# A change to a kernel

A Trainium2 kernel in raw Bass. Each change is traced through the code before it is run; then its result is given, and at the end why.

## The inputs

From the reference program:

~~~python
kernel_name = 'mk_gnn_preln_d2_gnn_r32_a035f3'
~~~

The reference program's inputs, by name, type and shape:

~~~text
x: float32 [50000, 128]
src: int32 [50000]
dst: int32 [50000]
edge_attr_50: float32 [50000, 50]
edge_weight: float32 [50000]
L1_gnn_We1: float32 [50, 128]
L1_gnn_be1: float32 [128]
L1_gnn_We2: float32 [128, 128]
L1_gnn_be2: float32 [128]
L1_gnn_Wn1: float32 [128, 128]
L1_gnn_bn1: float32 [128]
L1_gnn_Wn2: float32 [128, 128]
L1_gnn_bn2: float32 [128]
~~~

## The kernel

This version passes the check below. Parts that the changes do not touch are left out, as marked.

~~~python
import concourse.bass as bass
from concourse import mybir
from contextlib import ExitStack
ALU = mybir.AluOpType
ACT = mybir.ActivationFunctionType
F32 = mybir.dt.float32
F16 = mybir.dt.float16
BF16 = mybir.dt.bfloat16
I32 = mybir.dt.int32
N = 50000
D = 128
DE = 50
P = 128
Q = 32
T = N // P
TAIL = N - P * T
K = 10
NG = T // K
PAIRS = K // 2
RING = 8
ACT_K = 2
PACE = {1: 3, 2: 1}
AHEAD = {1: 4}
DEEP = 16
ZW = 132
# ... lines 26 to 28 left out
RSQRT_STEPS = 1 + 4 * NEWTON
# ... lines 30 to 34 left out
        self.eng, self.sem, self.start, self.n, self.waited = None, sem, 0, 0, waited
    def link(self, instruction, scalar=False):
        instruction.then_inc(self.sem, 1)
        self.n += 1
        self.eng.wait_ge(self.sem, self.start + self.n)
        if self.waited and scalar:
            self.eng.sem_inc(self.waited, 1)
    def enter(self, i, per_turn, first=0):
        self.before = self.start + self.n - first * per_turn
        self.start, self.n, self.per_turn = i * per_turn + self.before, 0, per_turn
    def leave(self, turns):
        assert self.n == self.per_turn, (self.n, self.per_turn)
        self.start, self.n = self.before + turns * self.per_turn, 0
def build(nc, x, src, dst, src_by_tile, dst_by_tile, attr_t, edge_weight, we1, be1, we2, be2, wn1, bn1, wn2, bn2, out):
    main = P * T
    with ExitStack() as ctx:
        def sb(name, shape, dt=F32):
            return ctx.enter_context(nc.sbuf_tensor(name, shape, dt))
        def sem(name):
            return ctx.enter_context(nc.semaphore(name))
        g_table = nc.dram_tensor("g_table", (N, D), F32).ap()
        z_table = nc.dram_tensor("z_table", (N + P, ZW), F32).ap()
        m_table = nc.dram_tensor("m_table", (N + P, D), F32).ap()
# ... lines 58 to 63 left out
        eps_d_all = sb("eps_d_all", [P, T + 1])
        ident = sb("ident", [P, P])
        before = sb("before", [P, 3 * P])
        spare_row = sb("spare_row", [P, 1])
        zeros = sb("zeros", [P, K * D])
        w1e, w2e, w1n, w2n = sb("w1e", [DE, D]), sb("w2e", [D, D]), sb("w1n", [D, D]), sb("w2n", [D, D])
        b1e, b1n = sb("b1e", [D, 1]), sb("b1n", [D, 1])
        b2e, b2n = sb("b2e", [3 * Q, D]), sb("b2n", [P, D])
# ... lines 72 to 74 left out
        steps, pool_steps = Steps(sem("dve_steps")), Steps(sem("pool_steps"), pool_waited)
# ... lines 76 to 104 left out
        ln_steps = 5 + RSQRT_STEPS
        def pairs(tiles):
            return [range(j, min(j + 2, tiles)) for j in range(0, tiles, 2)]
        def size(g):
            if isinstance(g, int) and g >= NG:
                return (1, TAIL) if g == NG else (0, 0)
            return K, P
        def node_groups(eng, group, steps=None, per_group=0):
# ... lines 113 to 121 left out
        class LayernormNodes:
            def __init__(self, stack, name, table, eps_d, dis, ahead):
                def buf(name_, shape):
                    return stack.enter_context(nc.sbuf_tensor(name_ + name, shape, F32))
                def flag(name_):
                    return stack.enter_context(nc.semaphore(name_ + name))
# ... lines 128 to 133 left out
            def load(self, sp, g, i, b, tiles, n):
                sp.dma_start(self.rows[0:n, b, 0:tiles, :], node_rows(self.table, g, tiles)).then_inc(self.rows_in[b], 16)
# ... lines 136 to 140 left out
            def norm(self, to, b, js, n):
                for j in js:
                    at = b * K + j
                    last = nc.scalar.activation(to[0:n, b, j, :], self.rows[0:n, b, j, 0:D], ACT.Relu,
                                                scale=self.coef[0:n, 0, at:at + 1], bias=self.coef[0:n, 1, at:at + 1])
                return last
            def coefficients(self, e, steps, g, b, slot, many, tiles, n, stage="both"):
# ... lines 148 to 165 left out
                    pair_of_groups(b, 0, b, stage if b < self.ahead else "both")
# ... lines 167 to 169 left out
                        pair_of_groups(i * RING + b, i, b, "both")
# ... lines 171 to 173 left out
                    pair_of_groups(i * RING + at, i, at, "both")
# ... lines 175 to 181 left out
        def node_rows(table, g, tiles):
            if tiles == 1:
                return table[main:N, :].rearrange("(t p) d -> p t d", t=1)
            return rows(table)[:, bass.ds(g * K, K), :]
# ... lines 186 to 188 left out
        with ExitStack() as ph:
            hot_q = ph.enter_context(nc.sbuf_tensor("hot_q", [P, 3, P, K], BF16))
            hot_r = ph.enter_context(nc.sbuf_tensor("hot_r", [P, 3, K, T + 1], BF16))
            iota_q = ph.enter_context(nc.sbuf_tensor("iota_q", [P, P, K], F16))
            q_short = ph.enter_context(nc.sbuf_tensor("q_short", [P, T + 1], F16))
            iota_r = ph.enter_context(nc.sbuf_tensor("iota_r", [P, T + 1], F16))
# ... lines 195 to 199 left out
            r_now = ph.enter_context(nc.sbuf_tensor("r_now1", [P, 3, K], F32))
            deg = ph.enter_context(nc.psum_tensor("deg", [P, 512], F32))
# ... lines 202 to 204 left out
            squares = ph.enter_context(nc.sbuf_tensor("squares", [P, ACT_K, T + 1], BF16))
# ... lines 206 to 213 left out
            def _(sp):
# ... lines 215 to 228 left out
                for b, (table, at, n) in enumerate(((z_table, N, P // 2), (z_table, N + P // 2, P // 2),
                                                    (m_table, main, TAIL // 2), (m_table, main + TAIL // 2, TAIL // 2))):
                    sp.dma_start(table[at:at + n, :], zeros[0:n, 0:table.shape[1]]).then_inc(stored[b], 16)
                for b in range(4, RING):
                    sp.dma_start(m_table[N + b:N + b + 1, :], zeros[0:1, 0:D]).then_inc(stored[b], 16)
            @block.gpsimd
            def _(pool):
# ... lines 236 to 242 left out
                               allow_small_or_imprecise_dtypes=True).then_inc(consts_set, 1)
                nc.gpsimd.memset(zeros[:, :], 0.0).then_inc(consts_set, 1)
                nc.gpsimd.memset(before[:, :], 1.0).then_inc(consts_set, 1)
                nc.gpsimd.memset(ident[:, :], 0.0).then_inc(consts_set, 1)
                pool.wait_ge(consts_set, 6)
# ... lines 248 to 254 stand in the diff
                pool.wait_ge(weights_in, 16 * 8)
                pool_steps.link(nc.gpsimd.tensor_copy(rest[:, :], b2e[:, :]))
                for quadrant in range(3):
                    pool_steps.link(nc.gpsimd.tensor_copy(b2e_terms[:, 0:D], rest[:, :]))
# ... lines 259 to 267 left out
            def _(dve):
# ... lines 269 to 294 left out
                with dve.Fori(0, NG // 3) as i:
                    for b in range(3):
# ... lines 297 to 303 left out
                        for j in range(K - ACT_K):
                            last = nc.vector.tensor_scalar(hot_r[:, b, j, :], iota_r[:, :], r_now[:, b, j:j + 1], None,
# ... lines 306 to 359 left out
        with ExitStack() as ph:
            def buf(name, shape, dt=F32):
                return ph.enter_context(nc.sbuf_tensor(name, shape, dt))
            def flag(name):
                return ph.enter_context(nc.semaphore(name))
# ... lines 365 to 371 left out
            def _(sp):
                def group(g, i, b, tiles, n):
                    sp.wait_ge(z_ready, g + 1)
                    if to := node_group_ahead(g, i, b, RING):
                        nodes_1.load(sp, *to)
                    sp.dma_start(node_rows(g_table, g, tiles), gt[0:n, b, 0:tiles, :]).then_inc(stored[b], 16)
                    sp.dma_start(node_rows(z_table[0:N, :], g, tiles), zt[0:n, b, 0:tiles, :]).then_inc(stored[b], 16)
# ... lines 379 to 386 left out
            def _(dve):
# ... lines 388 to 390 left out
                def group(g, i, b, tiles, n):
                    if to := node_group_ahead(g, i, b, AHEAD[1]):
                        nodes_1.stats(dve, *to[:3], range(to[3]), to[4]).then_inc(nodes_1.stats_ready, 1)
                    dve.wait_ge(stored[b], i * 32 + 16)
                    nc.vector.tensor_copy(zt[0:n, b, 0:tiles, D], d_all[0:n, bass.ds(g * K, tiles)])
                    steps.link(nc.vector.tensor_copy(s_now[0:n, b, 0:tiles], s_all[0:n, bass.ds(g * K, tiles)]))
                    dve.wait_ge(g_ready, g + 1)
                    for j in range(tiles):
                        last = nc.vector.scalar_tensor_tensor(
                            out=zt[0:n, b, j, 0:D], in0=xt[0:n, b, j, :], scalar=s_now[0:n, b, j:j + 1],
                            in1=gt[0:n, b, j, :], op0=ALU.mult, op1=ALU.add)
                    last.then_inc(z_ready, 1)
                node_groups(dve, group, steps, 1)
            @block.gpsimd
            def _(pool):
                nodes_1.pool_program(pool, "shift")
            @block.scalar
            def _(act):
                def group(g, i, b, tiles, n):
                    act.wait_ge(nodes_1.coef_ready, g + 1)
                    act.wait_ge(stored[b], i * 32 + 16)
                    nodes_1.norm(gt, b, range(tiles), n).then_inc(g_ready, 1)
                node_groups(act, group)
        def edge_layer(layer):
            mlp = layer == 2
            table, width, gather_i = (z_table, ZW, src_i) if mlp else (g_table, D, dst_i)
            key_f, keys_by_tile = (dst_f, dst_by_tile) if mlp else (src_f, src_by_tile)
            sums_table, sum_width = (m_table, D) if mlp else (z_table, ZW)
# ... lines 419 to 426 stand in the diff
                sums = buf("sums", [P, 2, K, sum_width])
# ... lines 428 to 438 stand in the diff
                gathered = [[flag(f"gathered{b}_{k}") for k in range(1 if mlp else PAIRS)] for b in range(2)]
                compared = flag("compared")
                rows_picked = flag("rows_picked")
                summed = flag("summed")
                sums_ready = flag("sums_ready")
                sums_added = flag("sums_added")
                added = flag("added")
                waited = flag("waited")
                if mlp:
                    ea = buf("ea", [DE, 2, K * P])
                    hidden = buf("hidden", [P, 2, 2 * P])
                    normed = buf("normed", [P, 2, K, D])
                    message = buf("message", [P, 2, 2, D])
                    st, small = buf("st", [P, 2 * K, 6]), buf("small", [P, 4, 2 * K])
                    coef, eps_d = buf("coef", [P, 2, 2, 2 * K]), buf("eps_d", [P, 2 * K])
                    zr, un = buf("zr", [P, 2, K, ZW]), buf("un", [P, 2, K, D])
# ... lines 455 to 484 stand in the diff
                        return (1, TAIL) if g == NG else (0, 0)
                    return K, P
                def pair_ahead(g, i, b, k, m):
# ... lines 488 to 493 stand in the diff
                        def edges(k, pair):
                            return (slice(2 * k * P, 2 * k * P + len(pair) * n),
                                    bass.ds(g * (K * P) + 2 * k * P, len(pair) * n))
                        for k, pair in enumerate(pairs(tiles)):
                            held, at = edges(k, pair)
                            sp.wait_ge(added, g * PAIRS + (k + PACE[layer]))
                            sp.sem_inc(waited, 1)
                            sp.wait_ge(compared, g * PAIRS + (k + 1))
                            sp.sem_inc(waited, 1)
                            sp.dma_start(spread[:, b, held],
                                         keys_by_tile[at].partition_broadcast(P)).then_inc(spread_in[b], 16)
                            if not mlp and tiles == K:
                                sp.dma_start(rows(m_table)[:, bass.ds(g * K + 2 * k, 2), :],
# ... lines 507 to 515 stand in the diff
                                held, at = edges(k, pair)
# ... lines 517 to 534 stand in the diff
                    pool.sem_inc(added, 3 * PAIRS - 1)
                    at = N + (P // 2 if mlp else 0)
                    pool.dma_start(m_table[at:at + P // 2, :], zeros[0:P // 2, 0:D]).then_inc(sums_added, 16)
                    def gather(b, j, n):
# ... lines 539 to 542 left out
                    def group(g, i, b, tiles, n):
                        ahead, ahead_n = size(g + look)
                        to = b if mlp else 1 - b
                        for k, pair in enumerate(pairs(tiles)):
# ... lines 547 to 560 left out
                            pool.wait_ge(sums_ready, g * PAIRS + (k + 3))
                            pool.sem_inc(waited, 1)
                            for j in pair:
                                pool.indirect_dma_start(
                                    sums_table[:, :], bass.IndirectOffsetOnAxis(sums_at[0:n, b, j:j + 1], axis=0),
                                    sums[0:n, b, j, :], None, compute_op=ALU.add).then_inc(sums_added, 16)
# ... lines 567 to 571 left out
                    pool.wait_ge(sums_added, 16 * (T + 2))
                @block.vector
                def _(dve):
                    steps.eng = dve
# ... lines 576 to 581 stand in the diff
                    def stage_keys(g, i, b, tiles, n):
                        cols = bass.ds(g * K, tiles)
                        if not mlp:
                            nc.vector.tensor_copy(weight[0:n, b, 0:tiles], ew[0:n, cols])
                        steps.link(nc.vector.tensor_copy(key[0:n, b, 0:tiles], key_f[0:n, cols]))
                        dve.wait_ge(spread_in[b], i * 16 * PAIRS + 16 * len(pairs(tiles)))
                        dve.wait_ge(summed, g * PAIRS + 1)
                    def compare(g, b, k, tiles, n):
                        dve.wait_ge(compared, g * PAIRS + (k + PAIRS))
                        for m, j in enumerate(pairs(tiles)[k]):
                            others = n if tiles == 1 else (m + 1) * P
# ... lines 593 to 605 stand in the diff
                    def pick_rows(g, b, tiles, n):
                        dve.wait_ge(compared, g * PAIRS + (len(pairs(tiles)) + PAIRS + 1))
# ... lines 608 to 623 stand in the diff
                            last = nc.vector.bn_stats(st[0:n, j, :], got[0:n, b, j, 0:D])
                        steps.link(last)
                        layernorm_coefficients(nc.vector, steps, n, both, eps_d[0:n, 0:both], None, st, small,
# ... lines 627 to 640 stand in the diff
                            dve.wait_ge(normed_ready, g + 1)
                        dve.wait_ge(filter_ready, p + 3)
                        dve.wait_ge(summed, p + PAIRS)
                        nc.vector.tensor_tensor(
                            message[0:n, (b + k) % 2, 0:len(pair), :], normed[0:n, b, pair[0]:pair[-1] + 1, :],
                            filter_p[(b + k) % 2][0:n, 0:len(pair) * D].rearrange("p (j d) -> p j d", d=D),
                            ALU.mult).then_inc(message_ready, 1)
                    def group(g, i, b, tiles, n):
                        nxt, nxt_n = size(g + 1)
                        if size(g + 2)[0]:
                            if not mlp:
                                for got_in in gathered[b]:
                                    dve.wait_ge(got_in, i * 32 + 32)
                            stage_indices(g + 2, b, *size(g + 2))
                        if nxt:
                            dve.wait_ge(rows_picked, g + 1)
                            stage_keys(g + 1, i + b, 1 - b, nxt, nxt_n)
                        for k in range(PAIRS):
                            if mlp and k < len(pairs(tiles)):
# ... lines 660 to 665 stand in the diff
                                norm(g + 1, i + b, 1 - b, nxt, nxt_n)
                        if nxt:
                            pick_rows(g + 1, 1 - b, nxt, nxt_n)
                    for g in range(2):
                        stage_indices(g, g, K, P)
                    stage_keys(0, 0, 0, K, P)
                    for k in range(PAIRS):
# ... lines 673 to 685 stand in the diff
                        for b in range(2):
# ... lines 687 to 704 stand in the diff
                        act.wait_ge(hid_summed, p + (PAIRS + 2))
                        act.wait_ge(filter_ready, p + 1)
                        nc.scalar.activation(hidden[:, (b + k) % 2, 0:len(pair) * n],
                                             hidden_p[(b + k) % 2][:, 0:len(pair) * n], ACT.Silu,
                                             bias=b1e[:, 0:1]).then_inc(hid_ready, 1)
                    def group(g, i, b, tiles, n):
                        for k, pair in enumerate(pairs(tiles)):
                            p = g * PAIRS + k
# ... lines 713 to 729 stand in the diff
                    pe.sem_inc(summed, PAIRS + 1)
# ... lines 731 to 736 stand in the diff
                        pe.wait_ge(hid_ready, p + 1)
                        cols = len(pair) * n
                        nc.tensor.matmul(hidden_p[(b + k) % 2][:, 0:cols], w1e[:, :],
                                         ea[:, b, 2 * k * P:2 * k * P + cols],
                                         start=True, stop=True).then_inc(hid_summed, 1)
                    def make_filter(p, g, i, b, k, pair, n):
                        bank_ = filter_p[(b + k) % 2]
                        pe.wait_ge(message_ready, p + 1)
                        nc.tensor.matmul(bank_[0:n, 0:len(pair) * D], first_rows[:, 0:n], b2e_terms[:, 0:len(pair) * D],
                                         start=True, stop=False, skip_group_check=True)
                        pe.wait_ge(hid_ready, p + 3)
                        for m in range(len(pair)):
                            last = nc.tensor.matmul(bank_[0:n, m * D:(m + 1) * D],
                                                    hidden[:, (b + k) % 2, m * n:(m + 1) * n], w2e[:, :],
                                                    start=False, stop=(m == len(pair) - 1), skip_group_check=True)
                        last.then_inc(filter_ready, 1)
# ... lines 753 to 771 stand in the diff
                                nc.tensor.matmul(bank_[:, 0:D], same_[:, P:2 * P], data[1], start=False, stop=True)
                                last = nc.tensor.matmul(bank_[:, D:2 * D], same_[:, 2 * P:3 * P], data[1],
                                                        start=True, stop=True)
                            last.then_inc(summed, 1)
# ... lines 776 to 782 left out
        uo = sb("uo", [P, DEEP, K, D])
        u_in = [sem(f"u_in{slot}") for slot in range(DEEP)]
        edge_layer(2)
        with ExitStack() as ph:
            def buf(name, shape, dt=F32):
                return ph.enter_context(nc.sbuf_tensor(name, shape, dt))
            def flag(name):
                return ph.enter_context(nc.semaphore(name))
# ... lines 791 to 900 stand in the diff
                            last = nc.tensor.matmul(bank_[0:n, m * D:(m + 1) * D],
                                                    hidden[:, (b + k) % 2, m * n:(m + 1) * n], w2n[:, :],
# ... lines 903 to 910 stand in the diff
def kernel(**inputs):
    import numpy as np
    import concourse.bacc as bacc
    from concourse.bass_utils import run_bass_kernel_spmd
# ... lines 915 to 930 left out
~~~

## The check

Each version is built for the chip and then run in the instruction-level simulator with its race detector on. The run must end, and the outputs must be finite and agree with the reference within bounds. A version can fail by a data race, a semaphore race, a deadlock, NaN or inf, wrong values, a read of memory that it has not written, or a refusal by the build. The simulator fills memory that was never written with NaN and refuses most reads of bytes that still belong to an earlier tile.

## Change 1, to the kernel above

~~~diff
--- before.py
+++ after.py
@@ -248,7 +248,7 @@
                 nc.gpsimd.affine_select(out=ident[:, :], in_=ident[:, :], compare_op=ALU.not_equal, fill=1.0, base=0,
                                         pattern=[[-1, P]], channel_multiplier=1).then_inc(consts_set, 1)
                 for at in (0, 2 * P):
-                    nc.gpsimd.affine_select(out=before[:, at:at + P], in_=before[:, at:at + P], compare_op=ALU.is_gt,
+                    nc.gpsimd.affine_select(out=before[:, at:at + P], in_=before[:, at:at + P], compare_op=ALU.is_ge,
                                             fill=0.0, base=0, pattern=[[-1, P]],
                                             channel_multiplier=1).then_inc(consts_set, 1)
                 pool_steps.eng = pool
@@ -419,8 +419,9 @@
             with ExitStack() as ph:
                 def buf(name, shape, dt=F32):
                     return ph.enter_context(nc.sbuf_tensor(f"{name}_{layer}", shape, dt))
-                def bank(name):
-                    return ph.enter_context(nc.psum_tensor(f"{name}_{layer}", [P, 2 * P], F32))
+                def halves(name):
+                    whole = ph.enter_context(nc.psum_tensor(f"{name}_{layer}", [P, 4 * P], F32))
+                    return [whole[:, 0:2 * P], whole[:, 2 * P:4 * P]]
                 def flag(name):
                     return ph.enter_context(nc.semaphore(f"{name}_{layer}"))
                 got = buf("got", [P, 2, K, width])
@@ -428,11 +429,10 @@
                 spread = buf("spread", [P, 2, K * P], I32)
                 same = buf("same", [P, 2, PAIRS, 3 * P])
                 dup = buf("dup", [P, K])
-                junk = buf("junk", [P, 2, 3 * P], BF16)
                 gather_at, sums_at = buf("gather_at", [P, 2, K], I32), buf("sums_at", [P, 2, K], I32)
                 key, weight = buf("key", [P, 2, K]), buf("weight", [P, 2, K])
                 detour = buf("detour", [P, K])
-                pair_sums = [bank(f"pair_sums{b}") for b in range(2)]
+                pair_sums = halves("pair_sums")
                 indices_staged = flag("indices_staged")
                 spread_in = [flag(f"spread_in{b}") for b in range(2)]
                 look = 2 if mlp else 1
@@ -455,30 +455,35 @@
                     r_now = buf("r_now", [P, 2, K])
                     rows_in = [flag(f"rows_in{b}") for b in range(2)]
                     u_normed, u_ready = flag("u_normed"), flag("u_ready")
+                    un_banks = [ph.enter_context(nc.psum_tensor(f"un_p{m}", [P, 4 * D], F32)) for m in range(3)]
+                    un_p = [un_banks[j // 4][:, j % 4 * D:j % 4 * D + D] for j in range(K)]
+                    turned_sums = buf("turned_sums", [P, 2, 2 * P])
+                    weighed_p = halves("weighed_p")
+                    turned_ready, weighed = flag("turned_ready"), flag("weighed")
                     u_stored = [flag(f"u_stored{b}") for b in range(2)]
-                    hidden_p = [bank(f"hidden_p{b}") for b in range(2)]
-                    filter_p = [bank(f"filter_p{b}") for b in range(2)]
+                    hidden_p, filter_p = halves("hidden_p"), halves("filter_p")
                     ea_in = [flag(f"ea_in{b}") for b in range(2)]
                     hid_summed = flag("hid_summed")
                     hid_ready = flag("hid_ready")
                     filter_ready, message_ready = flag("filter_ready"), flag("message_ready")
                     coef_ready, normed_ready = flag("coef_ready"), flag("normed_ready")
                 else:
+                    junk = buf("junk", [P, 2, 3 * P], BF16)
                     cleared, fill_set = flag("cleared"), flag("fill_set")
                 block = ph.enter_context(nc.Block())
                 def pairs(tiles):
                     return [range(j, min(j + 2, tiles)) for j in range(0, tiles, 2)]
-                def groups(eng, group, per_turn=None, first=0):
+                def groups(eng, group, per_turn=None, first=0, last=NG // 2 - 1):
                     for g in range(2 * first):
                         group(g, g // 2, g % 2, K, P)
-                    with eng.Fori(first, NG // 2 - 1) as i:
+                    with eng.Fori(first, last) as i:
                         if per_turn is not None:
                             steps.enter(i, per_turn)
                         for b in range(2):
                             group(i * 2 + b, i, b, K, P)
                     if per_turn is not None:
-                        steps.leave(NG // 2 - 1)
-                    for g in range(NG - 3, NG + 1):
+                        steps.leave(last)
+                    for g in range(2 * last, NG + 1):
                         group(g, g // 2, g % 2, *size(g))
                 def size(g):
                     if isinstance(g, int) and g >= NG:
@@ -488,6 +493,12 @@
                     g, i, b, k = (g + 1, i + b, 1 - b, k + m - PAIRS) if k + m >= PAIRS else (g, i, b, k + m)
                     tiles, n = size(g)
                     return (g * PAIRS + k, g, i, b, k, pairs(tiles)[k], n) if k < len(pairs(tiles)) else None
+                def keep_u(sp, g, b):
+                    if isinstance(g, int) and NG - DEEP <= g < NG:
+                        sp.dma_start(uo[:, g - (NG - DEEP), :, :], un[:, b, :, :]).then_inc(u_stored[b], 16)
+                    else:
+                        tiles, n = size(g)
+                        sp.dma_start(node_rows(g_table, g, tiles), un[0:n, b, 0:tiles, :]).then_inc(u_stored[b], 16)
                 @block.sync
                 def _(sp):
                     def group(g, i, b, tiles, n):
@@ -507,9 +518,9 @@
                                              zeros[:, 0:2 * D].rearrange("p (k d) -> p k d", d=D)).then_inc(cleared, 16)
                         if mlp:
                             if not isinstance(g, int) or g >= 2:
-                                sp.wait_ge(u_ready, g - 1)
+                                sp.wait_ge(u_ready, g)
                                 sp.sem_inc(waited, 1)
-                                sp.dma_start(node_rows(g_table, g - 2, K), un[:, b, :, :]).then_inc(u_stored[b], 16)
+                                keep_u(sp, g - 2, b)
                             sp.dma_start(zr[0:n, b, 0:tiles, :], node_rows(z_table[0:N, :], g, tiles)
                                          ).then_inc(rows_in[b], 16)
                             for k, pair in enumerate(pairs(tiles)):
@@ -517,18 +528,15 @@
                                 sp.wait_ge(hid_summed, g * PAIRS + (k + 1))
                                 sp.sem_inc(waited, 1)
                                 sp.dma_start(ea[:, b, held], attr_t[:, at]).then_inc(ea_in[b], 16)
-                    groups(sp, group, first=1 if mlp else 0)
                     if mlp:
+                        groups(sp, group, first=1, last=(NG - DEEP) // 2)
                         for g in (NG - 1, NG):
-                            sp.wait_ge(u_ready, g + 1)
-                            n = size(g)[1]
-                            sp.dma_start(node_rows(g_table, g, size(g)[0]), un[0:n, g % 2, 0:size(g)[0], :]
-                                         ).then_inc(u_stored[g % 2], 16)
+                            sp.wait_ge(u_ready, g + 2)
+                            keep_u(sp, g, g % 2)
                         for b in range(2):
                             sp.wait_ge(u_stored[b], 16 + 16 * len(range(b, NG + 1, 2)))
-                        for slot in range(DEEP):
-                            sp.dma_start(uo[:, slot, :, :], node_rows(g_table, slot, K)).then_inc(u_in[slot], 16)
                     else:
+                        groups(sp, group)
                         sp.wait_ge(cleared, 16 * NG * PAIRS)
                 @block.gpsimd
                 def _(pool):
@@ -576,6 +584,7 @@
                     dve.sem_inc(compared, PAIRS + 1)
                     if mlp:
                         dve.sem_inc(message_ready, 2)
+                        dve.sem_inc(u_ready, 1)
                     def stage_indices(g, b, tiles, n):
                         nc.vector.tensor_copy(gather_at[0:n, b, 0:tiles],
                                               gather_i[0:n, bass.ds(g * K, tiles)]).then_inc(indices_staged, 1)
@@ -593,13 +602,13 @@
                             at = m * P
                             mine, theirs = key[0:n, b, j:j + 1], spread[0:n, b, 2 * k * P:2 * k * P + others]
                             if mlp:
-                                nc.vector.tensor_scalar(same[0:n, b, k, at:at + others], theirs, mine, None,
-                                                        ALU.is_equal)
+                                marks = same[0:n, b, k, at:at + others]
                             else:
+                                marks = junk[0:n, (b + k) % 2, at:at + others]
                                 nc.vector.tensor_scalar(same[0:n, b, k, at:at + others], theirs, mine,
                                                         weight[0:n, b, j:j + 1], ALU.is_equal, ALU.mult)
                             last = nc.vector.scalar_tensor_tensor(
-                                out=junk[0:n, (b + k) % 2, at:at + others], in0=theirs, scalar=mine,
+                                out=marks, in0=theirs, scalar=mine,
                                 in1=before[0:n, at:at + others], op0=ALU.is_equal, op1=ALU.mult,
                                 accum_out=dup[0:n, j:j + 1])
                         last.then_inc(compared, 1)
@@ -608,16 +617,17 @@
                         mine, many, way = key[0:n, b, 0:tiles], dup[0:n, 0:tiles], detour[0:n, 0:tiles]
                         steps.link(nc.vector.tensor_scalar(way, mine, -1.0, spare_row[0:n, :], ALU.mult, ALU.add))
                         steps.link(nc.vector.scalar_tensor_tensor(out=way, in0=many, scalar=1.0, in1=way,
-                                                                  op0=ALU.min, op1=ALU.mult))
+                                                                  op0=ALU.is_gt, op1=ALU.mult))
                         dve.wait_ge(added, g * PAIRS + 2 * PAIRS)
                         nc.vector.tensor_tensor(sums_at[0:n, b, 0:tiles], mine, way, ALU.add).then_inc(rows_picked, 1)
-                    def norm(g, i, b, tiles, n):
-                        both = 2 * tiles
+                    def node_stats(g, i, b, tiles, n):
                         dve.wait_ge(rows_in[b], i * 16 + 16)
                         for j in range(tiles):
                             nc.vector.bn_stats(st[0:n, tiles + j, :], zr[0:n, b, j, 0:D])
-                        nc.vector.tensor_copy(eps_d[0:n, tiles:both], eps_d_all[0:n, bass.ds(g * K, tiles)])
+                        nc.vector.tensor_copy(eps_d[0:n, tiles:2 * tiles], eps_d_all[0:n, bass.ds(g * K, tiles)])
                         nc.vector.tensor_copy(r_now[0:n, b, 0:tiles], r_all[0:n, bass.ds(g * K, tiles)])
+                    def norm(g, i, b, tiles, n):
+                        both = 2 * tiles
                         dve.wait_ge(gathered[b][0], i * 16 * K + 16 * tiles)
                         nc.vector.tensor_scalar(eps_d[0:n, 0:tiles], got[0:n, b, 0:tiles, D], EPS, None, ALU.mult)
                         for j in range(tiles):
@@ -627,14 +637,12 @@
                                                coef[:, b, 0, :], coef[:, b, 1, :]).then_inc(coef_ready, 1)
                     def skip_part(g, i, b, tiles, n):
                         dve.wait_ge(u_normed, g + 1)
-                        here = un[0:n, b, 0:tiles, :]
+                        dve.wait_ge(u_stored[b], i * 16 + 16)
                         for j in range(tiles):
                             last = nc.vector.scalar_tensor_tensor(
                                 out=un[0:n, b, j, :], in0=zr[0:n, b, j, 0:D], scalar=r_now[0:n, b, j:j + 1],
-                                in1=un[0:n, b, j, :], op0=ALU.mult, op1=ALU.add)
-                        steps.link(last)
-                        nc.vector.tensor_tensor(here, here, b2n[0:n, :].unsqueeze(1).to_broadcast([n, tiles, D]),
-                                                ALU.add).then_inc(u_ready, 1)
+                                in1=un_p[j][0:n, :], op0=ALU.mult, op1=ALU.add)
+                        last.then_inc(u_ready, 1)
                     def send(g, b, k, pair, n):
                         p = g * PAIRS + k
                         if k == 0:
@@ -660,6 +668,8 @@
                                 send(g, b, k, pairs(tiles)[k], n)
                             if k < len(pairs(nxt)):
                                 compare(g + 1, 1 - b, k, nxt, nxt_n)
+                            if mlp and nxt and k == 0:
+                                node_stats(g + 1, i + b, 1 - b, nxt, nxt_n)
                             if mlp and k == 1:
                                 skip_part(g, i, b, tiles, n)
                             if mlp and nxt and k == 2:
@@ -673,13 +683,15 @@
                         compare(0, 0, k, K, P)
                     pick_rows(0, 0, K, P)
                     if mlp:
+                        node_stats(0, 0, 0, K, P)
                         norm(0, 0, 0, K, P)
-                    groups(dve, group, 2 * (3 + (2 + ln_steps if mlp else 0)))
+                    groups(dve, group, 2 * (3 + (1 + ln_steps if mlp else 0)))
                 @block.scalar
                 def _(act):
                     act.sem_inc(sums_ready, 2)
                     if mlp:
                         act.sem_inc(hid_ready, 2)
+                        act.sem_inc(turned_ready, 2)
                         for b in range(2):
                             act.sem_inc(u_stored[b], 16)
                     else:
@@ -687,18 +699,19 @@
                             nc.scalar.activation(sums[:, b, :, D:ZW], zeros[:, 0:K * (ZW - D)].rearrange(
                                 "p (k d) -> p k d", k=K), ACT.Copy).then_inc(fill_set, 1)
                         act.wait_ge(fill_set, 2)
-                    def norm(g, i, b, tiles, n):
+                    def norm(g, b, tiles, n):
                         act.wait_ge(coef_ready, g + 1)
                         for j in range(tiles):
                             last = nc.scalar.activation(
                                 normed[0:n, b, j, :], got[0:n, b, j, 0:D], ACT.Relu,
                                 scale=coef[0:n, b, 0, j:j + 1], bias=coef[0:n, b, 1, j:j + 1])
                         last.then_inc(normed_ready, 1)
-                        act.wait_ge(u_stored[b], i * 16 + 16)
+                    def node_norm(g, b, tiles, n):
+                        act.wait_ge(u_ready, g + 1)
                         for j in range(tiles):
                             at = tiles + j
                             last = nc.scalar.activation(
-                                un[0:n, b, j, :], zr[0:n, b, j, 0:D], ACT.Relu,
+                                un_p[j][0:n, :], zr[0:n, b, j, 0:D], ACT.Relu,
                                 scale=coef[0:n, b, 0, at:at + 1], bias=coef[0:n, b, 1, at:at + 1])
                         last.then_inc(u_normed, 1)
                     def hide(p, g, i, b, k, pair, n):
@@ -713,17 +726,27 @@
                             if mlp and (to := pair_ahead(g, i, b, k, 2)):
                                 hide(*to)
                             act.wait_ge(summed, p + (PAIRS + 2))
+                            if mlp:
+                                act.wait_ge(weighed, p + 1)
+                                nc.scalar.activation(
+                                    turned_sums[:, (b + k) % 2, 0:len(pair) * n],
+                                    pair_sums[(b + k) % 2][:, 0:len(pair) * n], ACT.Copy).then_inc(turned_ready, 1)
+                                act.wait_ge(weighed, p + 3)
+                            done = (weighed_p if mlp else pair_sums)[(b + k) % 2]
                             act.wait_ge(added, p + (PAIRS + 1))
                             nc.scalar.activation(
                                 sums[0:n, b, pair[0]:pair[-1] + 1, 0:D],
-                                pair_sums[(b + k) % 2][0:n, 0:len(pair) * D].rearrange("p (j d) -> p j d", d=D),
+                                done[0:n, 0:len(pair) * D].rearrange("p (j d) -> p j d", d=D),
                                 ACT.Copy).then_inc(sums_ready, 1)
                             if mlp and k == 3 and size(g + 1)[0]:
-                                norm(g + 1, i + b, 1 - b, *size(g + 1))
+                                norm(g + 1, 1 - b, *size(g + 1))
+                            if mlp and k == 4 and size(g + 1)[0]:
+                                node_norm(g + 1, 1 - b, *size(g + 1))
                     if mlp:
                         hide(*pair_ahead(0, 0, 0, 0, 0))
                         hide(*pair_ahead(0, 0, 0, 0, 1))
-                        norm(0, 0, 0, K, P)
+                        norm(0, 0, K, P)
+                        node_norm(0, 0, K, P)
                     groups(act, group)
                 @block.tensor
                 def _(pe):
@@ -731,6 +754,7 @@
                     if mlp:
                         pe.sem_inc(hid_summed, PAIRS + 1)
                         pe.sem_inc(filter_ready, 2)
+                        pe.sem_inc(weighed, 2)
                     def hide(p, g, i, b, k, pair, n):
                         if k == 0:
                             pe.wait_ge(ea_in[b], i * 16 * PAIRS + 16 * len(pairs(size(g)[0])))
@@ -753,19 +777,33 @@
                     def group(g, i, b, tiles, n):
                         for k, pair in enumerate(pairs(tiles)):
                             p = g * PAIRS + k
+                            bank_, same_ = pair_sums[(b + k) % 2], same[0:n, b, k, :]
                             if mlp:
                                 if to := pair_ahead(g, i, b, k, 2):
                                     hide(*to)
+                                pe.wait_ge(message_ready, p + 3)
+                                data = [message[0:n, (b + k) % 2, m, :] for m in range(len(pair))]
+                                pe.wait_ge(compared, p + (PAIRS + 2))
+                                pe.wait_ge(turned_ready, p + 1)
+                                if len(pair) == 2:
+                                    nc.tensor.matmul(bank_[:, 0:2 * P], data[1], same_[:, P:3 * P],
+                                                     start=True, stop=False, skip_group_check=True)
+                                nc.tensor.matmul(bank_[:, 0:n], data[0], same_[:, 0:n], start=(len(pair) == 1),
+                                                 stop=True, skip_group_check=True).then_inc(summed, 1)
                                 if to := pair_ahead(g, i, b, k, 1):
                                     make_filter(*to)
-                                pe.wait_ge(message_ready, p + 3)
-                                data = [message[0:n, (b + k) % 2, m, :] for m in range(len(pair))]
-                            else:
-                                pe.wait_ge(gathered[b][k], i * 32 + 16 * len(pair))
-                                data = [got[0:n, b, j, :] for j in pair]
+                                pe.wait_ge(turned_ready, p + 3)
+                                pe.wait_ge(sums_ready, p + 1)
+                                for m in range(len(pair)):
+                                    last = nc.tensor.matmul(weighed_p[(b + k) % 2][0:n, m * D:(m + 1) * D],
+                                                            turned_sums[:, (b + k) % 2, m * n:(m + 1) * n], w1n[:, :],
+                                                            start=True, stop=True)
+                                last.then_inc(weighed, 1)
+                                continue
+                            pe.wait_ge(gathered[b][k], i * 32 + 16 * len(pair))
+                            data = [got[0:n, b, j, :] for j in pair]
                             pe.wait_ge(compared, p + (PAIRS + 2))
                             pe.wait_ge(sums_ready, p + 1)
-                            bank_, same_ = pair_sums[(b + k) % 2], same[0:n, b, k, :]
                             last = nc.tensor.matmul(bank_[0:n, 0:D], same_[:, 0:n], data[0],
                                                     start=True, stop=(len(pair) == 1))
                             if len(pair) == 2:
@@ -791,110 +829,100 @@
             def banks(name):
                 return [ph.enter_context(nc.psum_tensor(f"{name}{b}", [P, 2 * P], F32)) for b in range(2)]
             mn = buf("mn", [P, RING, K, D])
-            mt, hidden = buf("mt", [P, 2, 2 * P]), buf("hidden5", [P, 2, 2 * P])
-            mt_p, hidden_p, out_p = banks("mt_p"), banks("hidden5_p"), banks("out_p")
+            hidden = buf("hidden5", [P, 2, 2 * P])
+            mt_p, out_p = banks("mt_p"), banks("out_p")
             sums_in = [flag(f"sums_in{b}") for b in range(RING)]
             rows_out = [flag(f"rows_out{slot}") for slot in range(DEEP)]
-            out_ready = flag("out_ready")
-            turned, mt_ready = flag("turned"), flag("mt_ready")
-            hid_summed, hid_ready = flag("hid5_summed"), flag("hid5_ready")
+            biased, out_ready = flag("biased"), flag("out_ready")
+            turned, hid_ready = flag("turned"), flag("hid5_ready")
             branch_summed, branch_added = flag("branch_summed"), flag("branch_added")
             block = ph.enter_context(nc.Block())
-            def pair_ahead(g, i, b, k, m):
+            turns = [*range(NG - DEEP, NG), *range(NG - DEEP), NG]
+            def pair_ahead(c, i, b, k, m):
                 if k + m >= PAIRS:
-                    g, i, b, k = g + 1, i + (b + 1) // DEEP, (b + 1) % DEEP, k + m - PAIRS
+                    c, i, b, k = c + 1, i + (b + 1) // DEEP, (b + 1) % DEEP, k + m - PAIRS
                 else:
                     k = k + m
-                tiles, n = size(g)
-                return (g * PAIRS + k, i, b, k, pairs(tiles)[k], n) if k < len(pairs(tiles)) else None
+                tiles, n = size(c)
+                return (c * PAIRS + k, i, b, k, pairs(tiles)[k], n) if k < len(pairs(tiles)) else None
             def deep_groups(eng, group):
                 with eng.Fori(0, NG // DEEP) as i:
                     for b in range(DEEP):
                         group(i * DEEP + b, i, b, K, P)
-                for g in range(NG // DEEP * DEEP, NG + 1):
-                    group(g, g // DEEP, g % DEEP, *size(g))
+                for c in range(NG // DEEP * DEEP, NG + 1):
+                    group(c, c // DEEP, c % DEEP, *size(c))
             @block.sync
             def _(sp):
-                def load(g):
-                    tiles, n = size(g)
-                    sp.dma_start(mn[0:n, g % RING, 0:tiles, :], node_rows(m_table[0:N, :], g, tiles)
-                                 ).then_inc(sums_in[g % RING], 16)
-                for g in range(RING):
-                    load(g)
-                for g in range(NG + 1):
-                    tiles, n = size(g)
-                    sp.wait_ge(out_ready, g + 1)
-                    if g + RING <= NG:
-                        load(g + RING)
-                    sp.dma_start(node_rows(out, g, tiles), uo[0:n, g % DEEP, 0:tiles, :]).then_inc(rows_out[g % DEEP], 16)
-                    before_, to = g - 2, g - 2 + DEEP
+                def load(c):
+                    tiles, n = size(c)
+                    sp.dma_start(mn[0:n, c % RING, 0:tiles, :], node_rows(m_table[0:N, :], turns[c], tiles)
+                                 ).then_inc(sums_in[c % RING], 16)
+                for c in range(RING):
+                    load(c)
+                for c in range(NG + 1):
+                    tiles, n = size(c)
+                    sp.wait_ge(out_ready, c + 1)
+                    if c + RING <= NG:
+                        load(c + RING)
+                    sp.dma_start(node_rows(out, turns[c], tiles), uo[0:n, c % DEEP, 0:tiles, :]
+                                 ).then_inc(rows_out[c % DEEP], 16)
+                    before_, to = c - 2, c - 2 + DEEP
                     if before_ >= 0 and to <= NG:
                         tiles, n = size(to)
                         sp.wait_ge(rows_out[to % DEEP], 16 * (before_ // DEEP + 1))
-                        sp.dma_start(uo[0:n, to % DEEP, 0:tiles, :], node_rows(g_table, to, tiles)
+                        sp.dma_start(uo[0:n, to % DEEP, 0:tiles, :], node_rows(g_table, turns[to], tiles)
                                      ).then_inc(u_in[to % DEEP], 16)
                 for slot in range(DEEP):
                     sp.wait_ge(rows_out[slot], 16 * len(range(slot, NG + 1, DEEP)))
             @block.vector
             def _(dve):
-                def group(g, i, b, tiles, n):
+                def add_bias(c, i, b, tiles, n):
                     dve.wait_ge(u_in[b], i * 16 + 16)
+                    here = uo[0:n, b, 0:tiles, :]
+                    nc.vector.tensor_tensor(here, here, b2n[0:n, :].unsqueeze(1).to_broadcast([n, tiles, D]),
+                                            ALU.add).then_inc(biased, 1)
+                def group(c, i, b, tiles, n):
+                    if size(c + 1)[0]:
+                        add_bias(c + 1, i + (b + 1) // DEEP, (b + 1) % DEEP, *size(c + 1))
+                    dve.wait_ge(biased, c + 1)
                     for k, js in enumerate(pairs(tiles)):
                         here = uo[0:n, b, js[0]:js[-1] + 1, :]
-                        dve.wait_ge(branch_summed, g * PAIRS + (k + 3))
-                        last = nc.vector.tensor_tensor(here, out_p[(b + k) % 2][0:n, 0:len(js) * D].rearrange(
+                        dve.wait_ge(branch_summed, c * PAIRS + (k + 3))
+                        nc.vector.tensor_tensor(here, out_p[(b + k) % 2][0:n, 0:len(js) * D].rearrange(
                             "p (j d) -> p j d", d=D), here, ALU.add).then_inc(branch_added, 1)
-                    dve.wait_ge(branch_added, g * PAIRS + (len(pairs(tiles)) + 2))
+                    dve.wait_ge(branch_added, c * PAIRS + (len(pairs(tiles)) + 2))
                     dve.sem_inc(out_ready, 1)
                 dve.sem_inc(branch_added, 2)
+                add_bias(0, 0, 0, K, P)
                 deep_groups(dve, group)
             @block.scalar
             def _(act):
                 act.sem_inc(hid_ready, 2)
-                def turn(p, i, b, k, js, n):
+                def hide(p, i, b, k, js, n):
                     act.wait_ge(turned, p + 1)
-                    act.wait_ge(hid_summed, p + 1)
-                    nc.scalar.activation(mt[:, (b + k) % 2, 0:len(js) * n], mt_p[(b + k) % 2][:, 0:len(js) * n],
-                                         ACT.Copy).then_inc(mt_ready, 1)
-                def hide(p, i, b, k, js, n):
-                    act.wait_ge(hid_summed, p + 3)
                     act.wait_ge(branch_summed, p + 1)
-                    nc.scalar.activation(hidden[:, (b + k) % 2, 0:len(js) * n], hidden_p[(b + k) % 2][:, 0:len(js) * n],
+                    nc.scalar.activation(hidden[:, (b + k) % 2, 0:len(js) * n], mt_p[(b + k) % 2][:, 0:len(js) * n],
                                          ACT.Silu, bias=b1n[:, 0:1]).then_inc(hid_ready, 1)
-                def group(g, i, b, tiles, n):
+                def group(c, i, b, tiles, n):
                     for k in range(len(pairs(tiles))):
-                        if to := pair_ahead(g, i, b, k, 2):
-                            turn(*to)
-                        if to := pair_ahead(g, i, b, k, 1):
-                            hide(*to)
-                turn(*pair_ahead(0, 0, 0, 0, 0))
-                turn(*pair_ahead(0, 0, 0, 0, 1))
-                hide(*pair_ahead(0, 0, 0, 0, 0))
+                        hide(*pair_ahead(c, i, b, k, 0))
                 deep_groups(act, group)
             @block.tensor
             def _(pe):
-                pe.sem_inc(hid_summed, 2)
                 pe.sem_inc(branch_summed, 2)
                 def turn(p, i, b, k, js, n):
                     if k == 0:
                         pe.wait_ge(sums_in[b % RING], i * (16 * DEEP // RING) + 16 * (b // RING + 1))
+                    pe.wait_ge(hid_ready, p + 1)
                     for m, j in enumerate(js):
                         last = nc.tensor.transpose(mt_p[(b + k) % 2][:, m * n:(m + 1) * n], mn[0:n, b % RING, j, :],
                                                    ident[0:n, 0:n])
                     last.then_inc(turned, 1)
-                def hide(p, i, b, k, js, n):
-                    pe.wait_ge(mt_ready, p + 1)
-                    pe.wait_ge(hid_ready, p + 1)
-                    nc.tensor.matmul(hidden_p[(b + k) % 2][:, 0:len(js) * n], w1n[:, :],
-                                     mt[:, (b + k) % 2, 0:len(js) * n],
-                                     start=True, stop=True).then_inc(hid_summed, 1)
-                def group(g, i, b, tiles, n):
+                def group(c, i, b, tiles, n):
                     for k, js in enumerate(pairs(tiles)):
-                        p, bank_ = g * PAIRS + k, out_p[(b + k) % 2]
-                        if to := pair_ahead(g, i, b, k, 2):
+                        p, bank_ = c * PAIRS + k, out_p[(b + k) % 2]
+                        if to := pair_ahead(c, i, b, k, 1):
                             turn(*to)
-                        if to := pair_ahead(g, i, b, k, 1):
-                            hide(*to)
                         pe.wait_ge(branch_added, p + 1)
                         pe.wait_ge(hid_ready, p + 3)
                         for m in range(len(js)):
@@ -903,8 +931,6 @@
                                                     start=True, stop=True)
                         last.then_inc(branch_summed, 1)
                 turn(*pair_ahead(0, 0, 0, 0, 0))
-                turn(*pair_ahead(0, 0, 0, 0, 1))
-                hide(*pair_ahead(0, 0, 0, 0, 0))
                 deep_groups(pe, group)
 INPUTS = ["x", "src", "dst", "src_by_tile", "dst_by_tile", "attr_t", "edge_weight", "L1_gnn_We1", "L1_gnn_be1",
           "L1_gnn_We2", "L1_gnn_be2", "L1_gnn_Wn1", "L1_gnn_bn1", "L1_gnn_Wn2", "L1_gnn_bn2"]
~~~

### Trace

1. The hunks in order.
   - `before` triangles go from `is_gt` to `is_ge`.
   - `bank` becomes `halves`: one [P, 512] F32 PSUM tensor cut in two, for `pair_sums`, `hidden_p`, `filter_p` and the new `weighed_p`.
   - `junk` moves to layer 1. New in layer 2: `un_p` (three banks), `turned_sums`, `turned_ready`, `weighed`.
   - `groups` gains `last`.
   - `keep_u` stores `un` to `uo` or `g_table`. The sync tail drops the `uo` loads that incremented `u_in[slot]`.
   - DVE: `u_ready` preset 1, masked `same`, `is_gt` in `pick_rows`, `node_stats` split from `norm`, bias add dropped from `skip_part`, step count changed.
   - ACT: `node_norm`, turned copies. PE: transposed sums and a `w1n` product.
   - Last phase: order `turns`, `add_bias`, no `mt` stage.

2. Masking. `before[p, f]` is now 1 for p >= f, so a first occurrence has `dup` 1 and `op0=ALU.is_gt` against 1.0 gives 0 (no detour), while later ones give 1. In layer 2 `same` holds equal keys with p >= f. The first occurrence f therefore sums all rows of its key, and the others go to the spare row. For the second tile, columns P:2P of `before` stay 1, so the first tile's rows collect every match. The values agree; in layer 1 `same` stays unmasked.

3. Transposed sums. `data[1]` is [n, 128] and `same_[:, P:3 * P]` is [n, 256], so the output is [128, 256] with `start=True`. The second matmul adds 0:n with `start=False`. No other matmul touches this bank in between, so the bits that `first_mm` set still hold. The single tail tile has n = 50000 - 49920 = 80 and uses `start=True`. The shape question closes.

4. Do the shared banks collide? The Trainium skill's PSUM page says two engines in one bank and quadrant collide even at disjoint columns.
   - `pair_sums`, pair p: PE passed `turned_ready >= p + 2` in pair p-1, and pair p-1's copy brings the preset 2 to p+2. ACT's read is over.
   - `weighed_p`, pair p: `turned_ready >= p + 3` comes from ACT's turned copy p, which ACT's queue places after its `sums` copy p-1.
   - `filter_p`, pair p+1: `message_ready >= p + 3` now stands before `make_filter`, so DVE has read half p.
   - `hidden_p`, pair p+2: ACT's `hide` p+1 precedes its turn of p-1, and PE waited for that turn.
   - Startup: could PE's `hide` of pair 1 run beside ACT's read of pair 0? `hid_ready >= 2` is met by the preset. The PE preamble that would order them is among the left-out lines, so this stays open.

5. Turned buffers. `weighed` is preset 2; ACT waits p+1 before rewriting slot p%2, which means pair p-2 has been multiplied. Then p+3 means pair p is done. For p=0 the values are 1 and 3, for p=2 they are 3 and 5. No cycle: PE needs turn p, and ACT needs `summed` p, issued earlier on PE. Sound.

6. Node half. `node_norm(g)` waits `u_ready >= g + 1`; the preset 1 plus groups 0..g-1 gives g+1, so `un_p` is free. `skip_part` waits `u_normed >= g + 1` and `u_stored[b] >= i * 16 + 16`, preset 16, so a prior store of `un[b]` has landed. It takes one PSUM input, which is legal on VectorE. Sync waits `u_ready >= g` before storing group g-2, and (g-2)+1+1 = g. The step total loses one link (the `skip_part` one), matching `1 + ln_steps`.

7. `keep_u` ranges. NG=39 and DEEP=16, so `last` = 23 // 2 = 11. The loop takes groups 2 to 21, and stores 0 to 19. The unrolled groups 22 to 39 store 20 to 37, and the tail stores 38 and 39. Groups 23 to 38 are written to `uo` slots 0 to 15. The final `u_stored` waits are 16 + 16*20 for each parity: even 0..38 is 20, odd 1..39 is 20. All bytes arrive, counted on `u_stored[b]`.

8. What went with the removed block? It held `for slot in range(DEEP): sp.dma_start(uo[:, slot, :, :], ...).then_inc(u_in[slot], 16)`. Does `keep_u` replace that increment? Its `uo` branch ends in `.then_inc(u_stored[b], 16)`, not `u_in`. `u_in` is created just ahead of `edge_layer(2)` and begins at 0.

9. The consumer: `add_bias(0, 0, 0, K, P)` runs `dve.wait_ge(u_in[b], i * 16 + 16)`, so `u_in[0] >= 16`. The remaining increment is in the last phase's sync program: the load for `to` = c - 2 + 16, sent to `u_in[to % DEEP]`. The first is at c=2, for `to`=16, slot 0. Sync reaches it only after `sp.wait_ge(out_ready, c + 1)` for c=0, 1 and 2.

10. Does anything raise `out_ready` earlier? Its only increment is `dve.sem_inc(out_ready, 1)` in DVE's `group`, behind `add_bias(0)`. DVE waits for `u_in[0]`, sync waits for `out_ready >= 1`, and the load that would raise `u_in[0]` lies behind that wait. Could a preset hide in left-out lines? The new last phase is printed whole through its DVE, ACT and PE preambles, with presets only for `branch_added`, `hid_ready` and `branch_summed`. The earlier version brought each slot to 16 by the removed loads, and an untouched hidden preset would have made its equal wait vacuous. The steady count agrees: chunk 16 waits for 32, whereas one load gives 16. The cycle stands.

11. The rest of the last phase. ACT's `hide` waits `turned`, fed by PE from `sums_in`; PE's `turn` p+1 waits `hid_ready >= p + 2`, so pair p-1's read is over. Those streams begin, then stop at `branch_added`, which DVE never raises. The order `turns` maps c=0..15 to groups 23..38, matching the `uo` slots.

12. Weighing. The missing `u_in` increment stops every schedule at the first `add_bias`, and nothing printed can release it. The startup order on `hidden_p` would come earlier but rests on left-out lines, so it is only possible. The forecast is that edge layer 2 finishes and the last phase hangs with DVE on `u_in[0]` and sync on `out_ready`.

Verdict before the run: it deadlocks (chance of passing: 4 in 100).

### Result

The version failed with a data race.

~~~text
PsumBankConflict: PSUM bank conflict (core 0): Activation READ(pair_sums_1) and the earlier PE WRITE(pair_sums_1) both use PSUM bank 0, partitions 0-31, and nothing orders them: the earlier instruction is PE instruction #398 and engine Activation is only synchronized with PE instructions through #395.
Prior Instruction I-3558 :  PE Matmult out=[dt.float32@pair_sums_1_set+384:[[512, 128], [1, 128]]] in=[dt.float32@got_1_set+384:[[2560, 128], [1, 128]], dt.float32@same_1_set+640:[[3840, 128], [1, 128]]] start_tensor_calc=True stop_tensor_calc=True tile_size=(128, 128) tile_position=(0, 0)  update:S[summed_1]++1
Current Instruction I-3421 : ACT Activation wait:S[added_1]>=R[Activation_tmp_3418] out=[dt.float32@sums_1_set:[[2640, 128], [132, 2], [1, 128]]] in=[dt.float32@pair_sums_1_set:[[512, 128], [1, 256]], 0, 1, 0] func=ActivationFunctionType.Copy  update:S[sums_ready_1]++1
~~~

## Trying a fix

Activation's copy I-3421 reads pair_sums_1 columns 0:256 while PE matmul I-3558 (#398) has written from column 384. `pair_sums = halves("pair_sums")` put both halves in one bank for layer 1 too. There PE waits only `sums_ready >= p + 1`, preset 2: pair p-2 is read, pair p-1 may be in progress. Layer 1 lacks layer 2's `turned_ready` waits. Two full-bank tensors restore separation and keep the double buffering that a later wait would remove.

The same slip is in `hidden_p`: the preset lets PE `hide` 1 pass while ACT reads half 0, and `hide` 2 needs only ACT's `hide` 0. `hid_ready >= p + 2` orders each after p-1. Steps 8 to 10's missing `u_in` count is supplied by a preset of 16 per slot.

~~~diff
--- before.py
+++ after.py
@@ -433,5 +433,5 @@
                 key, weight = buf("key", [P, 2, K]), buf("weight", [P, 2, K])
                 detour = buf("detour", [P, K])
-                pair_sums = halves("pair_sums")
+                pair_sums = halves("pair_sums") if mlp else [halves(f"pair_sums{b}")[0] for b in range(2)]
                 indices_staged = flag("indices_staged")
                 spread_in = [flag(f"spread_in{b}") for b in range(2)]
@@ -759,5 +759,5 @@
                         if k == 0:
                             pe.wait_ge(ea_in[b], i * 16 * PAIRS + 16 * len(pairs(size(g)[0])))
-                        pe.wait_ge(hid_ready, p + 1)
+                        pe.wait_ge(hid_ready, p + 2)
                         cols = len(pair) * n
                         nc.tensor.matmul(hidden_p[(b + k) % 2][:, 0:cols], w1e[:, :],
@@ -894,4 +894,6 @@
                     dve.sem_inc(out_ready, 1)
                 dve.sem_inc(branch_added, 2)
+                for slot in range(DEEP):
+                    dve.sem_inc(u_in[slot], 16)
                 add_bias(0, 0, 0, K, P)
                 deep_groups(dve, group)
~~~

Layer 1's two sums now lie in different banks. In layer 2 PE's `hide` p waits for ACT's `hide` p-1, whose filter wait PE has already met, so no cycle forms. Preset 16 plus one load per reuse gives 16, 32 and 48, as `add_bias` asks. Layer 1 needs two PSUM banks, layer 2 still seven. The remaining risk is a left-out preamble or Pool wait, or another fault behind these; passing is more likely than not. Chance of passing: 77 in 100.

The patched version passed the check.

The run confirms that the three hunks together pass; none was tested alone, and no chip run was made. Separate banks cure the race, giving up the shared bank in layer 1. "There PE waits only `sums_ready >= p + 1`" is true of waits on ACT alone: `gathered` and `compared` stand there too. The race at `hide` 1 was a guess at PE's left-out preamble. At `hide` 2 the old wait for `hid_ready >= 3` needs only ACT's `hide` 0, as the text says, so only a wait among the left-out lines could keep it off ACT's `hide` 1; otherwise the hunk is needed.

## Why change 1 failed

The deciding rule is in the message and on the Trainium skill's PSUM page: engines collide by bank and quadrant, even at disjoint columns. Before the change each parity had its own `bank` tensor of half a bank's size. That those tensors, and the full-bank ones of the patch, lie in different banks rests on the allocator, which is not printed, but it fits both passes. A chip would be harmed where the accesses overlap: the page measured TensorE writes against ScalarE reads, with `PSUM_COLLISION` and wrong data.

The trace in hindsight. Step 4 went wrong. It knew the bank rule but cleared "`pair_sums`, pair p: PE passed `turned_ready >= p + 2` in pair p-1", a wait that stands only under `if mlp:`. Layer 1 takes the path after `continue`, and no step traced it for shared banks.

Step 12's statement that edge layer 2 finishes was wrong: the run stopped in layer 1. Step 11's clause that DVE never raises `branch_added` is also false as written: `dve.sem_inc(branch_added, 2)` stands before `add_bias(0, 0, 0, K, P)`, so PE would stop only at pair 2, where it waits for 3.

The hang of steps 8 to 10 was not reached in the failing version, and no run shows it. Its reasoning holds on the printed lines: the removed loads were the first increments of `u_in`, and `add_bias` still waits for 16. The patched version supplies that count with `dve.sem_inc(u_in[slot], 16)`. The data are already in `uo`, because sync's final `u_stored` waits cover those writes.

Step 4's line on `hidden_p` is also false at p = 0: the turn of pair -1 is only the preset of `turned_ready`, so that wait does not order PE's `hide` 2 after ACT's `hide` 1. Whether the left-out preamble orders the startup on `hidden_p`, at `hide` 1 or `hide` 2, stays unsettled: the patched version adds a wait there, and no run was made with that line alone.

To carry over. When double buffers are merged into one PSUM bank, recheck every path that uses them, here both layers: a wait that protects one half two pairs back does not keep another engine off the neighbouring half.
